# A change to a kernel

A Trainium2 kernel in raw Bass. Each change is traced through the code before it is run; then its result is given, and at the end why.

## The inputs

From the reference program:

~~~python
kernel_name = 'mk_macaron_d1_jaxref_r8_de7a00'
~~~

The reference program's inputs, by name, type and shape:

~~~text
L0_attn_x: float32 [8, 256, 128]
L0_attn_w_q: float32 [128, 128]
L0_attn_w_k: float32 [128, 128]
L0_attn_w_v: float32 [128, 128]
L0_attn_w_o: float32 [128, 128]
L0_ffn_Wg: float32 [128, 8]
L0_ffn_bg: float32 [8]
L0_ffn_W1: float32 [8, 128, 512]
L0_ffn_b1: float32 [8, 512]
L0_ffn_W2: float32 [8, 512, 128]
L0_ffn_b2: float32 [8, 128]
L0_ffn_gamma: float32 [128]
L0_ffn_beta: float32 [128]
~~~

## The kernel

This version passes the check below. Parts that the changes do not touch are left out, as marked.

~~~python
from contextlib import ExitStack
import concourse.bass as bass
import numpy as np
from concourse import mybir
F32 = mybir.dt.float32
F32R = mybir.dt.float32r
U32 = mybir.dt.uint32
ALU = mybir.AluOpType
ACT = mybir.ActivationFunctionType
AX = mybir.AxisListType
P = 128
BATCH, SEQ, D = 8, 256, 128
HEADS, HD = 16, 8
EXPERTS, HID = 8, 512
LN_EPS = 1e-5
TOKENS = BATCH * SEQ
TILES = TOKENS // P
GT = 4
GROUPS = TILES // GT
CH = HID // P
BT = SEQ // P
HG = 4
SLOT = P // HG
TU = 16
SU = 8
SCALE = HD ** -0.5
M0, M1 = 6, 7
STEPS = 8
MAX_BUF, EXP_BUF = 2, 1
EXP_BANK = 2 * MAX_BUF
PICKS, TABLES, PHASES = 2, 2, 2
PAIRS = TILES // 2
SLOTS = PICKS * TILES + EXPERTS - 1
EARLY = (9, 13)
FIRST_DONE = (17, 23)
EARLY_PAIRS = (4, 5)
# ... lines 37 to 43 stand in the diff
X_BANK, H_BANK, G_BANK, Y_BANK = 0, 1, 2, 3
SECOND_G = 5
ONE_G = 32
# ... lines 47 to 53 stand in the diff
GATE_STEPS = 5
CONSTS = dict(bg=EXPERTS, iota8=EXPERTS, iota=SLOTS, round=ORDERS, room=EXPERTS, step=ORDERS, prow=1,
              gamma=D, beta=D, eye=P, wg=EXPERTS, ones_at=1)
def unit_tiles(u):
    return (GT * u, GT) if u < FIRST_UNIT else (BT * (u - FIRST_UNIT), BT)
def unit_pairs(u):
    return (2 * u, 2 * u + 1) if u < FIRST_UNIT else (PAIRS + u - FIRST_UNIT,)
def pair_unit(q):
    return (q // 2, 2 * (q % 2)) if q < PAIRS else (FIRST_UNIT + q - PAIRS, 0)
def sum_before(u):
    return u if u < FIRST_UNIT else u + 1
def stats_before(u):
    return GT * min(u, FIRST_UNIT) + BT * max(0, u - FIRST_UNIT)
def turn_place(u):
    if u < FIRST_UNIT:
        return 4 + u % 2, 0
    return (7, 256) if u < FIRST_UNIT + 5 else (1, 0) if u == FIRST_UNIT + 5 else (4, 256)
def logits_place(u):
    if u < FIRST_UNIT:
        return 6, 0
    return (6, 256) if u < FIRST_UNIT + 5 else (2, 0) if u == FIRST_UNIT + 5 else (4, 0)
def rank_place(u):
    return (7, 0) if u < FIRST_UNIT else (0, 256) if u == FIRST_UNIT + 4 else (6, 256)
def total_place(k):
    return ((7, 64), (7, 64), (0, 320), (4, 64))[k]
def table_slots(k):
    early = EARLY[k // TABLES]
    return (0, early) if k % TABLES == 0 else (early, SLOTS - early)
def slot_group(phase, i):
    early = EARLY[phase]
    first, last = (0, early) if i < early else (early, SLOTS)
    start = i - (i - first) % 4
    return start, min(4, last - start)
def g_bank(n):
    s = n % SLOTS
    return G_BANK if s % 2 == 0 or (n < SLOTS and s >= ONE_G) else SECOND_G
def g_bank_before(n):
    earlier = [m for m in range(n) if g_bank(m) == g_bank(n)]
    return earlier[-1] + 1 if earlier else 0
def scattered_of(phase, blocks, s):
    return 16 * len(range(s, phase * SLOTS + blocks, YB))
class Steps:
    def __init__(self, base):
        self.base, self.n = base, 0
    def up(self):
# ... lines 99 to 102 left out
def build(nc, x, w1, w2, b, consts, rank_mats, ids, fill, watt, rope, sel, out):
    with ExitStack() as ctx:
# ... lines 105 to 108 left out
        ps = ctx.enter_context(nc.psum_tensor("ps", [P, 8, 512], F32))
        sorted_x = nc.dram_tensor("sorted_x", [SROWS, ROW], F32, kind="Internal").ap()
        expert_y = nc.dram_tensor("expert_y", [PICKS * TOKENS + SROWS, D], F32, kind="Internal").ap()
        x_tok = sb("x_tok", [P, TILES, D])
        w1_hi = sb("w1_hi", [P, EXPERTS, HID], F32R)
        w1_lo = sb("w1_lo", [P, EXPERTS, HID], F32R)
        w2_hl = sb("w2_hl", [P, EXPERTS, CH, 2, D], F32R)
        b_rows = sb("b_rows", [P, D], F32R)
        pick_r = sb("pick_r", [P, PB, P], F32R)
        const = sb("const", [P, sum(CONSTS.values())])
        at, named = 0, {}
# ... lines 120 to 128 left out
        ids_sb = sb("ids_sb", [P, PICKS, TILES], U32)
# ... lines 130 to 139 left out
        rows1 = sb("rows1", [P, TILES, 1 + ROW])
        rows2 = sb("rows2", [P, 3, 2, ROW])
# ... lines 142 to 145 left out
        xn = x_t[:, BT * D:2 * BT * D].rearrange("p (t d) -> p t d", t=BT)
        logits = sb("logits", [P, GT, EXPERTS])
        top = sb("top", [P, GT, 8])
        top_at = sb("top_at", [P, GT, 8], U32)
        top_f = sb("top_f", [P, GT, PICKS])
        gap = sb("gap", [P, TILES])
        e2 = sb("e2", [P, TILES])
        share = sb("share", [P, PICKS, TILES])
        picks = sb("picks", [P, 2, PICKS, GT, EXPERTS])
# ... lines 155 to 157 left out
        ranks = sb("ranks", [P, PICKS, GT, EXPERTS])
        place_f = sb("place_f", [P, PICKS, GT])
        place_at = sb("place_at", [P, 2, PICKS, GT], U32)
# ... lines 161 to 163 left out
        pads_at = sb("pads_at", [P, EXPERTS], U32)
        expert_of = sb("expert_of", [P, SLOTS], U32)
        row_of = sb("row_of", [P, SLOTS], U32)
# ... lines 167 to 175 left out
        y_got = sb("y_got", [P, 2, PICKS, BT, D])
# ... lines 177 to 181 left out
        key_u = spare[:, 544:544 + SLOTS].bitcast(U32)
        count_u, blocks_u = spare[:, 592:608].bitcast(U32), spare[:, 608:624].bitcast(U32)
        b_raw, tri_raw, base_raw = spare[:, 0:HID + D], spare[:, 640:640 + P], spare[:, 768:768 + EXPERTS]
# ... lines 185 to 192 left out
        x_rows = stage[:, 0:XB * ROW].rearrange("p (s n) -> p s n", s=XB)
# ... lines 194 to 197 left out
        y_end = stage[:, 4096:6144].rearrange("p (b k t d) -> p b k t d", b=BATCH // 2, k=PICKS, t=BT)
        bx = sb("bx", [P, 2, P], F32R)
        bx_hi, bx_lo = bx[:, 0, :], bx[:, 1, :]
        bg_hi = ring_hi[:, 2048:3072].rearrange("p (s c n) -> p s c n", s=2, c=CH)
        bg_lo = ring_hi[:, 3072:4096].rearrange("p (s c n) -> p s c n", s=2, c=CH)
        x_rows2 = arena[:, 2048:2048 + XB * ROW].rearrange("p (s n) -> p s n", s=XB)
        def x_row(n, cols):
            return (x_rows if n < SLOTS else x_rows2)[:, n % XB, cols]
# ... lines 206 to 227 left out
        consts_set, halved, const_split = sem("consts_set"), sem("halved"), sem("const_split")
# ... lines 229 to 243 left out
        bx_filled, bx_hi_done, bx_lo_done, picked, h_filled, g_done = (
            sem("bx_filled"), sem("bx_hi_done"), sem("bx_lo_done"), sem("picked"), sem("h_filled"), sem("g_done"))
# ... lines 246 to 267 left out
        def tiles(g, n=GT):
            return bass.ds(g * n, n)
        @block.sync
        def _(sp):
            row_regs = [sp.alloc_register(f"row{i}") for i in range(4)]
            pad_regs = [sp.alloc_register(f"pad_row{i}") for i in range(EXPERTS)]
            def write_padding():
                sp.wait_ge(sched, SCHED_AT[1] + 1)
                sp.load(pad_regs, pads_at[0:1, 0:EXPERTS])
                for e in range(EXPERTS):
                    row = sp.snap(pad_regs[e], min_val=0, max_val=EXPERTS * ROOM - P)
                    sp.dma_start(sorted_x[bass.ds(row, P), :], fill[e * ROOM:e * ROOM + P, :]).then_inc(padded, 16)
            def refill():
                for e in range(EXPERTS):
                    rows = slice(e * ROOM, (e + 1) * ROOM)
                    sp.dma_start(sorted_x[rows, :], fill[rows, :]).then_inc(refilled, 16)
# ... lines 284 to 288 left out
            def load_rows(phase, first, last):
                for i in range(first, last):
# ... lines 291 to 296 left out
                    row = sp.snap(row_regs[i - start], min_val=0, max_val=SROWS - P)
                    sp.dma_start(x_row(n, slice(0, ROW)), sorted_x[bass.ds(row, P), :])\
# ... lines 299 to 302 left out
            def load_y(dst, b):
                for k in range(PICKS):
                    first = k * TOKENS + b * SEQ
                    sp.dma_start(dst[:, k, :, :], expert_y[first:first + SEQ, :].rearrange("(t p) d -> p t d", p=P))\
# ... lines 307 to 318 left out
            dead = slice(EXPERTS * ROOM, SROWS)
            sp.dma_start(sorted_x[dead, :], fill[dead, :]).then_inc(padded, 16)
# ... lines 321 to 351 left out
            table_ready(3)
            load_rows(1, EARLY[1], FIRST_DONE[1] + XB)
            blocks_scattered(1, FIRST_DONE[1])
            load_y(y_got[:, 0, :, :, :], 0)
            load_y(y_got[:, 1, :, :, :], 1)
            load_rows(1, FIRST_DONE[1] + XB, 36)
            sp.wait_ge(x_done, BATCH + 1)
            load_y(y_got[:, 0, :, :, :], 2)
            load_rows(1, 36, 37)
            sp.wait_ge(x_done, BATCH + 2)
            load_y(y_got[:, 1, :, :, :], 3)
            load_rows(1, 37, SLOTS)
            for b in range(BATCH // 2):
                store(b)
            blocks_scattered(1, SLOTS)
            for b in range(BATCH // 2, BATCH):
                load_y(y_end[:, b - BATCH // 2, :, :, :], b)
            for b in range(BATCH // 2, BATCH):
                store(b)
            sp.wait_ge(stored, 16 * BATCH)
        @block.gpsimd
        def _(gp):
            def att_rstd(i):
                _, var_ready, rstd_ready = att_norm
                gp.wait_ge(var_ready, i + 1)
                gp.tensor_tensor(rstd[:, :], mv[:, :, 1], eps[:, 0:BT], ALU.add).then_inc(rstd_ready, 1)
                gp.wait_ge(rstd_ready, 2 * i + 1)
                gp.tensor_tensor(rstd[:, :], rstd[:, :], neg_half[:, 0:BT], ALU.pow).then_inc(rstd_ready, 1)
            def pre_rstd(u):
                first, many = unit_tiles(u)
                t = slice(first, first + many)
                gp.wait_ge(var_ready, u + 1)
                gp.tensor_tensor(frstd[:, t], fmv[:, t, 1], eps[:, 0:many], ALU.add).then_inc(rstd_ready, 1)
                gp.wait_ge(rstd_ready, 2 * u + 1)
                gp.tensor_tensor(frstd[:, t], frstd[:, t], neg_half[:, 0:many], ALU.pow).then_inc(rstd_ready, 1)
            def post_rstd_of(i):
                gp.wait_ge(post_var, i + 1)
                gp.tensor_tensor(prstd[:, i % 2, :], pmv[:, i % 2, :, 1], eps[:, 0:BT], ALU.add).then_inc(post_rstd, 1)
                gp.wait_ge(post_rstd, 2 * i + 1)
                gp.tensor_tensor(prstd[:, i % 2, :], prstd[:, i % 2, :], neg_half[:, 0:BT], ALU.pow)\
                    .then_inc(post_rstd, 1)
            def gate_exp(phase):
                gp.wait_ge(gap_ready, FIRST_UNIT if phase == 0 else UNITS)
                gp.tensor_tensor(e2[:, :], euler[:, :], gap[:, :], ALU.pow).then_inc(e2_ready, 1)
            def second_ids(q):
# ... lines 397 to 403 stand in the diff
                u, first = pair_unit(q)
                if q == PAIRS:
                    gp.wait_ge(refilled, 16 * EXPERTS)
                gp.wait_ge(ids_set, q + 2)
                gp.wait_ge(rows2_done, q + 1)
                gp.wait_ge(place_ready, u + 1)
                for t in ts:
                    at = first + t
                    gp.indirect_dma_start(
                        sorted_x, bass.IndirectOffsetOnAxis(ap=place_at[:, u % 2, 0, at:at + 1], axis=0),
                        rows1[:, 2 * r + t, 1:1 + ROW], None).then_inc(scattered[r], 16)
                    gp.indirect_dma_start(
                        sorted_x, bass.IndirectOffsetOnAxis(ap=place_at[:, u % 2, 1, at:at + 1], axis=0),
                        rows2[:, q % 3, t, :], None).then_inc(scattered[r], 16)
            def add_beta(phase, g):
                gp.wait_ge(ln_done, g + 1 if phase == 0 else FIRST_UNIT + 2 * g + 2)
                gp.tensor_tensor(x_tok[:, tiles(g), :], x_tok[:, tiles(g), :],
                                 bet.unsqueeze(1).broadcast_to([P, GT, D]), ALU.add).then_inc(beta_added, 1)
            def low_rotated(b, p):
                gp.wait_ge(rot_hi_done, b + 1)
                gp.tensor_tensor(rot_lo[:, p, :, :], rot, rot_hi[:, p, :, :].bitcast(F32),
                                 ALU.subtract).then_inc(rot_ready, 1)
# ... lines 426 to 432 stand in the diff
                    gate_exp(0)
                if i == 8:
                    gp.tensor_scalar(bet, bet, 0.5, None, ALU.mult).then_inc(halved, 1)
                    gp.tensor_scalar(gam, gam, 0.5, None, ALU.mult).then_inc(halved, 1)
                if i == 10:
                    gp.memset(arena[:, 0:2048], 1.0).then_inc(ones_set, 1)
                    gp.wait_ge(halved, 2)
                if 12 <= i < 12 + GROUPS:
                    add_beta(0, i - 12)
                if 21 <= i < 23:
                    post_rstd_of(i - 21)
                if i == 24:
                    att_rstd(0)
                if i == 26:
                    att_rstd(1)
                if i == 29:
                    low_rotated(0, 0)
                if i == 31:
                    low_rotated(1, 1)
            def beside_second(i):
                if i == 0:
                    second_ids(2 * PAIRS - 1)
                if i == 1:
                    pre_rstd(UNITS - 1)
                if 2 <= i < 4:
                    scatter(2 * PAIRS - 2, i - 2)
                if i == 5:
                    scatter(2 * PAIRS - 1, 0, 1)
                if i == 7:
                    gate_exp(1)
                if 13 <= i < 13 + GROUPS:
                    add_beta(1, i - 13)
                if 27 <= i < 37 and i % 3 == 0:
                    post_rstd_of(BATCH + (i - 27) // 3)
            def blocks(phase):
                for i in range(SLOTS):
                    scatter_y(phase * SLOTS + i)
                    if phase == 0:
                        beside_first(i)
                    else:
                        beside_second(i)
            def batch(b, p, norm, more):
                if b >= 2:
                    second_ids(PAIRS + b - 2)
                if b == BATCH - 1:
                    scatter(PAIRS + b - 3, 0, 1)
                elif b >= 3:
                    scatter(PAIRS + b - 3, 0)
                if b >= 1:
                    pre_rstd(FIRST_UNIT + b - 1)
                if more:
                    low_rotated(b + 2, p)
                if norm:
                    post_rstd_of(b + 3)
                    att_rstd(b + 3)
                if 3 <= b < BATCH - 1:
                    scatter(PAIRS + b - 3, 1)
            gp.memset(neg_half[:, :], -0.5).then_inc(consts_set, 1)
            gp.memset(euler[:, :], float(np.exp(1.0))).then_inc(consts_set, 1)
            gp.memset(eps[:, :], LN_EPS).then_inc(consts_set, 1)
            gp.memset(ones_r[:, :].bitcast(F32), 1.0).then_inc(consts_set, 1)
            gp.memset(b_rows[:, :].bitcast(F32), 0.0).then_inc(consts_set, 1)
            for r in range(2):
                gp.memset(members[:, r, 0:FRONT, :].bitcast(F32), 0.0).then_inc(consts_set, 1)
            gp.memset(prefix[:, :, 0:EXPERTS], 0.0).then_inc(consts_set, 1)
# ... lines 498 to 504 stand in the diff
            gp.wait_ge(consts_set, CONSTS_SET)
            pre_rstd(0)
            second_ids(0)
            second_ids(1)
            pre_rstd(1)
            second_ids(2)
            pre_rstd(2)
            scatter(0, 0, 1)
            pre_rstd(3)
            scatter(1, 0, 1)
            second_ids(3)
            scatter(2, 0, 1)
            second_ids(4)
            scatter(3, 0, 1)
            second_ids(5)
            scatter(4, 0, 1)
            second_ids(6)
            scatter(5, 0, 1)
            second_ids(7)
            scatter(6, 0, 1)
            scatter(7, 0, 1)
            blocks(0)
            post_rstd_of(2)
            att_rstd(2)
            for b in range(BATCH):
                batch(b, b % 2, b + 3 < BATCH, b + 2 < BATCH)
            second_ids(2 * PAIRS - 2)
            scatter(2 * PAIRS - 3, 0, 1)
            blocks(1)
            for b in range(BATCH // 2, BATCH):
                post_rstd_of(BATCH + b)
        @block.tensor
        def _(pe):
            expert_regs = [pe.alloc_register(f"pe_expert{i}") for i in range(4)]
            def pass3(out_ap, wh, wl, vh, vl, start=True, stop=True):
                pe.matmul(out_ap, wh, vh, start=start, stop=False)
                pe.matmul(out_ap, wh, vl, start=False, stop=False)
                return pe.matmul(out_ap, wl, vh, start=False, stop=stop)
            def keep_busy(bank, many):
                for _ in range(many):
                    pe.matmul(ps[:, bank, :], w1_hi[:, 0, 0:P], w1_hi[:, 0, :], start=True, stop=True)
            def ones_busy(bank, many):
                for _ in range(many):
                    pe.matmul(ps[:, bank, :].rearrange("p (c n) -> p c n", c=CH), ones_r[:, :],
                              ones_r[:, :].unsqueeze(1).broadcast_to([P, CH, P]), start=True, stop=True)
            def transpose_x(u):
# ... lines 551 to 555 left out
                for t in range(many):
                    mm = pe.transpose(ps[:, bank, col + t * P:col + (t + 1) * P], rows1[:, first + t, 0:D], ident)
# ... lines 558 to 599 left out
            def head():
                pe.wait_ge(consts_set, 4)
# ... lines 602 to 607 left out
                pe.wait_ge(consts_set, CONSTS_SET)
# ... lines 609 to 629 left out
            def turn_rows(n):
# ... lines 631 to 633 left out
                pe.transpose(ps[:, X_BANK, 0:P], x_row(n, slice(0, D)), ident).then_inc(bx_filled, 1)
            def up(n, e):
# ... lines 636 to 639 left out
                hi = w1_hi[:, bass.ds(e, 1), :].rearrange("p a n -> p (a n)")
                lo = w1_lo[:, bass.ds(e, 1), :].rearrange("p a n -> p (a n)")
                pe.matmul(o, bx_hi, hi, start=True, stop=False)
                pe.matmul(o, bx_hi, lo, start=False, stop=False)
                pe.matmul(o, bx_lo, hi, start=False, stop=True).then_inc(h_filled, 1)
# ... lines 645 to 654 left out
            def down(n, e):
# ... lines 656 to 659 left out
                both, one = ps[:, Y_BANK, 0:2 * D], ps[:, Y_BANK, 0:D]
                for c in range(CH):
                    w = w2_hl[:, bass.ds(e, 1), c, :, :].rearrange("p a h n -> p (a h n)")
                    w_hi = w2_hl[:, bass.ds(e, 1), c, 0, :].rearrange("p a n -> p (a n)")
# ... lines 664 to 671 left out
            def blocks(phase):
                n0 = phase * SLOTS
# ... lines 674 to 683 left out
                for s in range(SLOTS + 2):
                    if s == 0 and phase == 0:
                        pe.wait_ge(w_split, 5)
                        turn_rows(n0)
# ... lines 688 to 692 left out
                    if s < SLOTS:
                        up(n0 + s, experts[s])
                    if s + 1 < SLOTS:
                        turn_rows(n0 + s + 1)
# ... lines 697 to 700 left out
                    if 1 <= s <= SLOTS:
                        turn_g(n0 + s - 1)
                    if s >= 2:
                        down(n0 + s - 2, experts[s - 2])
# ... lines 705 to 726 left out
            def values(b, p, bank=M1):
                for t in range(BT):
                    rows = slice(t * P, (t + 1) * P)
# ... lines 730 to 739 left out
            def scores_part(p, u, gg, bank):
                pair, t, jp = u // 4, u // 2 % 2, (u + 1) % 2
                for jj in range(2):
                    r = slice(SLOT * (2 * jp + jj), SLOT * (2 * jp + jj + 1))
# ... lines 744 to 747 left out
            def scores_t_part(p, v, gg):
                pair, t, jp = v // 4, v // 2 % 2, v % 2
                g = 2 * pair + gg
                for jj in range(2):
                    r = slice(SLOT * (2 * jp + jj), SLOT * (2 * jp + jj + 1))
# ... lines 753 to 824 left out
            def project_out(b, bank=M0):
                pe.wait_ge(yt_ready, b + 1)
                for t in range(BT):
                    rows = slice(t * P, (t + 1) * P)
# ... lines 829 to 970 left out
                    pe.wait_ge(rank_steps, 2 * (u - 2) + 1)
                    turn_y(b, 1)
                if s == 2:
                    router(u - 1)
                    transpose_y(b, M1)
                if s == 4:
                    rank(u - 1)
                if s == 7:
                    rank(u)
                    totals(3)
            def amid_second(s):
                b = BATCH - 1
                u = FIRST_UNIT + b
                if s == 3:
                    project_out(b, M1)
                if s == 5:
                    pe.wait_ge(gate_steps, GATE_STEPS * (u - 1) + 1)
                    transpose_x(u)
                if s == 6:
                    router(u)
            def attention():
                pe.wait_ge(y_done, SLOTS)
                keep_busy(X_BANK, 5)
                first_scores(SU - 1)
                pe.wait_ge(qs_ready, 1)
                place(1, 1, 0, M1)
                pe.wait_ge(v_ready, 1)
                place(1, 1, 1, M0)
                for b in range(BATCH):
                    batch(b, b % 2, b > 0, b + 1 < BATCH, b + 2 < BATCH)
            pe.wait_ge(const_loaded, 32)
            head()
            blocks(0)
            attention()
            blocks(1)
        @block.scalar
        def _(act):
            def copy_x(u):
                bank, col = turn_place(u)
                wide = unit_tiles(u)[1] * P
                if u >= 1:
                    act.wait_ge(logits_filled, u)
                act.wait_ge(xt_filled, u + 1)
                act.activation(x_t[:, 0:wide], ps[:, bank, col:col + wide], ACT.Copy).then_inc(xt_copied, 1)
            def second_rows(q):
# ... lines 1016 to 1022 stand in the diff
                act.activation(w2_hl[:, e, :, 0, :], w_raw[:, 1, e, :].rearrange("p (c n) -> p c n", c=CH), ACT.Copy)\
                    .then_inc(w_hi_done, 1)
                act.wait_ge(w_folded, e + 1)
                act.activation(w1_hi[0:P - 1, e, :], ps[0:P - 1, e % 4, :], ACT.Copy).then_inc(w_hi_done, 1)
            def head():
                copy_x(0)
                second_rows(0)
                second_rows(1)
                copy_x(1)
                second_rows(2)
                act.wait_ge(b_loaded, 48)
                act.activation(b1_hi, b_raw[0:EXPERTS, 0:HID], ACT.Copy).then_inc(b1_steps, 1)
                for e in range(4):
                    split_high(e)
                copy_x(2)
                copy_x(3)
                split_high(4)
                split_high(5)
                second_rows(3)
                split_high(6)
                split_high(7)
                second_rows(4)
                second_rows(5)
            def rows_high(n):
# ... lines 1047 to 1053 stand in the diff
                    if i == table_slots(TABLES * phase + part)[0]:
                        act.wait_ge(sched_ready, TABLES * phase + part + 1)
                if n >= PB:
                    act.wait_ge(y_filled, n - PB + 1)
                act.activation(pick_r[:, n % PB, :], ones_r[:, :].bitcast(F32), ACT.Identity,
                               bias=mask[:, i:i + 1], scale=0.0).then_inc(picked, 1)
            def gelu(n):
                s = n % 2
                act.wait_ge(h_filled, n + 1)
                if n >= 2:
                    act.wait_ge(gt_filled, n - 1)
                act.activation(g_full[:, s, :], ps[:, H_BANK, :], ACT.Gelu).then_inc(g_done, 1)
            def g_high(n):
                s = n % 2
                act.wait_ge(gt_filled, n + 1)
                if n >= 2:
                    act.wait_ge(y_filled, n - 1)
                act.activation(bg_hi[:, s, :, :], ps[:, g_bank(n), :].rearrange("p (c n) -> p c n", c=CH), ACT.Copy)\
                    .then_inc(gt_hi_done, 1)
            def blocks(phase):
                n0 = phase * SLOTS
                if phase == 0:
                    rows_high(n0)
                    pick(n0)
                for s in range(SLOTS + 1):
                    if s < SLOTS:
                        gelu(n0 + s)
                    if s + 1 < SLOTS:
                        rows_high(n0 + s + 1)
                        pick(n0 + s + 1)
                    if s >= 1:
                        g_high(n0 + s - 1)
                    if phase == 0:
                        beside_first(s)
                    else:
                        beside_second(s)
                    if phase == 0 and s == SLOTS - 1:
                        act.activation(act_pad[:, :], neg_half[:, 0:1], ACT.Exp)
            def a_copy_x(b, p):
                act.wait_ge(a_xt_filled, b + 1)
                act.activation(ax_hi[:, p, :], ps[:, M1, 0:SEQ], ACT.Copy).then_inc(a_xhi_done, 1)
            def copy_values(b, p, bank=M1):
                act.wait_ge(v_filled, b + 1)
                act.activation(v4[:, p, :, :, 0:HD],
                               ps[:, bank, 0:SEQ].rearrange("p (t h c) -> p t h c", t=BT, h=HEADS),
                               ACT.Copy).then_inc(v_ready, 1)
# ... lines 1100 to 1103 left out
            def copy_shifted(b, pair, bank=M0):
                act.wait_ge(qs_filled, 2 * b + pair + 1)
                act.activation(qs4[:, 2 * pair:2 * pair + 2, :],
                               ps[:, bank, :].rearrange("p (g n) -> p g n", g=2), ACT.Copy).then_inc(qs_ready, 1)
# ... lines 1108 to 1112 left out
            def copy_weighed(b, pair):
                act.wait_ge(pv_filled, 2 * b + pair + 1)
                act.activation(y4[:, 2 * pair:2 * pair + 2, :],
                               ps[:, M0 + pair, :].rearrange("p (g n) -> p g n", g=2), ACT.Copy).then_inc(y4_ready, 1)
            def copy_y(b, bank=M0):
                act.wait_ge(yt_filled, b + 1)
                act.activation(yt_hi, ps[:, bank, 0:SEQ], ACT.Copy).then_inc(ythi_done, 1)
# ... lines 1120 to 1157 left out
            def split_sel(half):
                act.wait_ge(att_loaded, 32)
                act.activation(sel_r[:, 2 * half:2 * half + 2, :, :].rearrange("p a g m -> p (a g m)"),
                               sel_raw[:, 1024 * half:1024 * half + 1024], ACT.Copy).then_inc(att_split, 1)
            def split_wa():
                act.wait_ge(att_loaded, 32)
                act.activation(wa_hi[:, :, :].rearrange("p a m -> p (a m)"), wa_raw, ACT.Copy).then_inc(att_split, 1)
# ... lines 1165 to 1214 left out
            act.dma_start(spare[:, HID + D:HID + D + P + EXPERTS + P], rank_mats).then_inc(b_loaded, 16)
            act.dma_start(b_raw[0:EXPERTS, :], b).then_inc(b_loaded, 16)
            act.dma_start(b_raw[SLOT:SLOT + EXPERTS, :], b).then_inc(b_loaded, 16)
            act.wait_ge(consts_set, 3)
# ... lines 1219 to 1226 left out
        def _(vec):
# ... lines 1228 to 1236 left out
            def norm_apply(dst, src, count, norm, i):
# ... lines 1238 to 1240 left out
                for t in range(count):
                    last = vec.tensor_scalar(dst(t), src(t), mv[:, t, 0:1], rstd[:, t:t + 1],
                                             ALU.subtract, ALU.mult)
# ... lines 1244 to 1257 left out
            def pre_apply(u):
# ... lines 1259 to 1261 left out
                for t in range(first, first + many):
                    op = vec.tensor_scalar(rows1[:, t, 0:D], x_tok[:, t, :], fmv[:, t, 0:1], frstd[:, t:t + 1],
                                           ALU.subtract, ALU.mult)
# ... lines 1265 to 1273 left out
            def gating(u):
# ... lines 1275 to 1283 left out
                vec.tensor_tensor(gap[:, first:first + many], top[:, 0:many, 1], top[:, 0:many, 0], ALU.subtract)\
# ... lines 1285 to 1289 left out
                vec.tensor_copy(top_f[:, 0:many, :], top_at[:, 0:many, 0:PICKS]).then_inc(gate_steps, at.up())
                vec.wait_ge(gate_steps, at.now())
                for k in range(PICKS):
# ... lines 1293 to 1308 left out
            def placing(u):
# ... lines 1310 to 1313 left out
                vec.tensor_tensor(ranks[:, :, 0:many, :], picks[:, u % 2, :, 0:many, :],
                                  rank.unsqueeze(1).broadcast_to([P, PICKS, many, EXPERTS]), ALU.mult)\
                    .then_inc(rank_steps, 1)
                vec.wait_ge(rank_steps, 2 * u + 1)
                for k in range(PICKS):
# ... lines 1319 to 1325 left out
            def rank_blocks(k):
# ... lines 1327 to 1332 left out
                own, front = slice(EXPERTS, EXPERTS + ORDERS), EXPERTS
# ... lines 1334 to 1354 left out
                vec.tensor_tensor(one[:, own], z[:, EXPERTS:EXPERTS + ORDERS], z[:, 0:ORDERS], ALU.subtract)\
                    .then_inc(sched, at.up())
                vec.tensor_tensor(jump[:, 0:ORDERS - 1], z[:, 1:ORDERS], z[:, EXPERTS:EXPERTS + ORDERS - 1],
                                  ALU.subtract)
# ... lines 1359 to 1374 left out
            def list_blocks(k, first_part=True, last_part=True):
                phase, part = k // TABLES, k % TABLES
                first, many = table_slots(k)
                slots = slice(first, first + many)
# ... lines 1379 to 1381 left out
                own, front = slice(EXPERTS, EXPERTS + ORDERS), EXPERTS
# ... lines 1383 to 1412 left out
                if part == 0:
# ... lines 1414 to 1416 left out
                    vec.tensor_tensor(taken_by[:, :], taken[:, own], taken[:, front - 1:front - 1 + ORDERS],
                                      ALU.subtract).then_inc(sched, at.up())
# ... lines 1419 to 1429 left out
            def split_low(e):
                vec.wait_ge(w_hi_done, 2 * e + 2)
                vec.tensor_tensor(w1_lo[0:P - 1, e, :], ps[0:P - 1, e % 4, :], w1_hi[0:P - 1, e, :].bitcast(F32),
                                  ALU.subtract)
                vec.tensor_tensor(w2_hl[:, e, :, 1, :], w_raw[:, 1, e, :].rearrange("p (c n) -> p c n", c=CH),
                                  w2_hl[:, e, :, 0, :].bitcast(F32), ALU.subtract).then_inc(w_split, 1)
            def split_b():
                hi, lo, own = slice(0, EXPERTS), slice(SLOT, SLOT + EXPERTS), slice(HID, HID + D)
                vec.wait_ge(consts_set, CONSTS_SET)
# ... lines 1439 to 1441 left out
                vec.tensor_tensor(b1_lo, b_raw[hi, 0:HID], b1_hi.bitcast(F32), ALU.subtract).then_inc(b1_steps, 1)
                vec.wait_ge(b_steps, 2)
                vec.tensor_tensor(b_rows[lo, :], b_raw[lo, own], b_rows[lo, :].bitcast(F32), ALU.subtract)\
                    .then_inc(b_steps, 1)
            def head():
                pre_stats(0)
                pre_stats(1)
                pre_apply(0)
                pre_stats(2)
                pre_apply(1)
                vec.wait_ge(b_loaded, 48)
                vec.tensor_copy(ident_r[:, :], ident).then_inc(const_split, 1)
                vec.tensor_copy(tri_r[:, :], tri_raw).then_inc(const_split, 1)
                vec.tensor_copy(base_r[:, 0, :], base_raw).then_inc(const_split, 1)
                vec.wait_ge(consts_set, CONSTS_SET)
                logits_of(0)
                gating(0)
                add_chosen(0)
                logits_of(1)
                placing(0)
                pre_stats(3)
                gating(1)
                add_chosen(1)
                split_b()
                placing(1)
                vec.wait_ge(b_steps, 3)
                vec.wait_ge(b1_steps, 2)
                pre_apply(2)
                pre_apply(3)
                rank_blocks(0)
                list_blocks(0)
                split_low(0)
                logits_of(2)
                gating(2)
                split_low(1)
                add_chosen(2)
                split_low(2)
                logits_of(3)
                split_low(3)
                gating(3)
                split_low(4)
                add_chosen(3)
                split_low(5)
                placing(2)
                split_low(6)
                placing(3)
# ... lines 1488 to 1494 stand in the diff
                vec.wait_ge(gt_hi_done, n + 1)
                vec.tensor_tensor(bg_lo[:, s, :, :].rearrange("p c n -> p (c n)"), ps[:, g_bank(n), :],
                                  bg_hi[:, s, :, :].rearrange("p c n -> p (c n)").bitcast(F32), ALU.subtract)\
                    .then_inc(gt_lo_done, 1)
            def y_out(n):
                vec.wait_ge(y_filled, n + 1)
                if n >= YB:
                    vec.wait_ge(y_scattered[n % YB], 16 * (n // YB))
                vec.tensor_reduce(y_rows[:, n % YB, :], ps[:, Y_BANK, 0:2 * D].rearrange("p (h d) -> p d h", h=2),
                                  AX.X, ALU.add)\
                    .then_inc(y_done, 1)
            def blocks(phase):
                n0 = phase * SLOTS
                rows_low(n0)
# ... lines 1509 to 1518 stand in the diff
                        beside_second(s)
            def low_wa():
                vec.wait_ge(att_split, 3)
                vec.tensor_tensor(wa_lo[:, :, :].rearrange("p a m -> p (a m)"), wa_raw,
                                  wa_hi[:, :, :].rearrange("p a m -> p (a m)").bitcast(F32), ALU.subtract)\
                    .then_inc(att_split, 1)
            def combine(i, sum_part=True, apply_part=True, stats_part=None):
                phase, b = i // BATCH, i % BATCH
                at_end = phase == 1 and b >= BATCH // 2
                stats_part = sum_part if stats_part is None else stats_part
                got = y_end[:, b - BATCH // 2, :, :, :] if at_end else y_got[:, b % 2, :, :, :]
                if sum_part:
                    vec.wait_ge(y_loaded[b], 32 * (phase + 1))
                    vec.wait_ge(share_steps, 3 * phase + 3)
                    for k in range(PICKS):
                        for t in range(BT):
                            c = b * BT + t
                            old = rows1[:, c, 0:D] if k == 0 else got[:, 0, t, :]
                            op = vec.scalar_tensor_tensor(got[:, 0, t, :], got[:, k, t, :], share[:, k, c:c + 1], old,
                                                          ALU.mult, ALU.add)
                        op.then_inc(sums, 1)
                        if k == 0:
                            vec.wait_ge(sums, 3 * i + 1)
                if stats_part:
                    vec.wait_ge(sums, 3 * i + 2)
                    for t in range(BT):
                        op = vec.bn_stats(pstats[:, i % 2, t, :], got[:, 0, t, :])
                    op.then_inc(sums, 1)
                    vec.wait_ge(sums, 3 * i + 3)
                    if i >= 2:
                        vec.wait_ge(x_done, i - 1)
                    vec.memset(pads[:, 2:3], 0.0)
                    for t in range(BT):
                        op = vec.bn_aggr(pmv[:, i % 2, t, :], pstats[:, i % 2, t, :])
                    op.then_inc(post_var, 1)
                if apply_part:
                    vec.wait_ge(post_var, i + 1)
                    vec.wait_ge(post_rstd, 2 * i + 2)
                    vec.wait_ge(halved, 2)
                    for t in range(BT):
                        op = vec.scalar_tensor_tensor(got[:, 1, t, :], got[:, 0, t, :], pmv[:, i % 2, t, 0:1], gam,
                                                      ALU.subtract, ALU.mult)
                    op.then_inc(post_steps, 1)
                    vec.wait_ge(post_steps, i + 1)
                    vec.wait_ge(beta_added, GROUPS * phase + b // 2 + 1)
# ... lines 1564 to 1574 left out
            def a_low_x(b, p):
                vec.wait_ge(a_xhi_done, b + 1)
                vec.tensor_tensor(ax_lo[:, p, :], ps[:, M1, 0:SEQ], ax_hi[:, p, :].bitcast(F32),
                                  ALU.subtract).then_inc(a_xlo_done, 1)
# ... lines 1579 to 1615 left out
            def low_y(b, bank=M0):
                vec.wait_ge(ythi_done, b + 1)
                vec.tensor_tensor(yt_lo, ps[:, bank, 0:SEQ], yt_hi.bitcast(F32), ALU.subtract).then_inc(yt_ready, 1)
# ... lines 1619 to 1754 left out
                    list_blocks(3, last_part=False)
                if s == 9:
                    list_blocks(3, first_part=False)
                if s == 13:
                    shares(1)
                if 28 <= s < 40:
                    i = BATCH + (s - 28) // 3
                    part = (s - 28) % 3
                    combine(i, sum_part=part == 0, stats_part=part == 1, apply_part=part == 2)
            def attention():
                maxima(0, SU - 1)
                negate(0, 1)
                for b in range(BATCH):
                    batch(b, b % 2, b > 0, b + 1 < BATCH, b + 2 < BATCH, b + 3 < BATCH)
            vec.sem_inc(max_done, MAX_BUF)
            vec.sem_inc(att_done, 1)
            vec.wait_ge(const_loaded, 32)
            head()
            blocks(0)
            attention()
            blocks(1)
            first = BATCH + BATCH // 2
            combine(first, apply_part=False)
            combine(first + 1, apply_part=False)
            combine(first, sum_part=False)
            combine(first + 2, apply_part=False)
            combine(first + 1, sum_part=False)
            combine(first + 3, apply_part=False)
            combine(first + 2, sum_part=False)
            combine(first + 3, sum_part=False)
def shape_constants():
    pair = np.arange(HD // 2, dtype=np.float32)
    angle = np.power(np.float32(10000.0), np.float32(2.0) * pair / np.float32(HD)).astype(np.float32)
    theta = (np.arange(SEQ, dtype=np.float32)[:, None] * angle[None, :]).astype(np.float32)
    cos, sin = np.cos(theta).astype(np.float32), np.sin(theta).astype(np.float32)
    rope = np.zeros((P, 2, SEQ), np.float32)
    for c in range(P):
        rope[c, 0] = cos[:, c % HD // 2]
        rope[c, 1] = sin[:, c % HD // 2] * (1 if c % 2 else -1)
    sel = np.zeros((P, 4, HG, P), np.float32)
    parts = ((0, 2), (1,), (0, 1), (2,))
    for kind, eights in enumerate(parts):
        for h in range(HEADS):
            g, j = h // 4, h % 4
            for r in eights:
                for c in range(HD):
# ... lines 1801 to 1807 stand in the diff
    rank_mats[1:, P + EXPERTS:-1] = np.eye(P - 1)
    rank_mats[0, P + EXPERTS:-1] = -1.0
    return dict(rope=rope, sel=sel.reshape(P, -1), ids=ids, fill=fill.view(np.float32), rank_mats=rank_mats)
def fixed_columns():
    eight = np.arange(EXPERTS, dtype=np.float32)
    i = np.arange(SLOTS, dtype=np.float32)
    first = (KEY + TILES + 1) * np.tile(eight, 2)
    after = np.append(first[1:], KEY * (EXPERTS - 1) + EXPERTS * (TILES + 1))
    rounding = np.repeat(np.array([P - 1, 0], np.float32), EXPERTS)
    ones_at = np.zeros((P, 1), np.float32)
    ones_at[24::SLOT] = 1.0
    prow = np.full((P, 1), -1.0, np.float32)
    prow[0:EXPERTS, 0] = prow[SLOT:SLOT + EXPERTS, 0] = eight
    return dict(iota8=eight, iota=i, round=rounding, room=eight * ROOM, step=(after - first).astype(np.float32), prow=prow, eye=np.eye(P, dtype=np.float32), ones_at=ones_at)
def kernel(L0_attn_x, L0_attn_w_q, L0_attn_w_k, L0_attn_w_v, L0_attn_w_o, L0_ffn_Wg, L0_ffn_bg, L0_ffn_W1,
           L0_ffn_b1, L0_ffn_W2, L0_ffn_b2, L0_ffn_gamma, L0_ffn_beta):
    import concourse.bacc as bacc
    from concourse.bass_utils import run_bass_kernel_spmd
    swap = np.arange(P).reshape(-1, 2)[:, ::-1].reshape(-1)
    wq, wk, wv, wo = (np.asarray(w) for w in (L0_attn_w_q, L0_attn_w_k, L0_attn_w_v, L0_attn_w_o))
    w1, w2 = np.asarray(L0_ffn_W1), np.asarray(L0_ffn_W2)
    columns = dict(fixed_columns(), bg=L0_ffn_bg, gamma=L0_ffn_gamma, beta=L0_ffn_beta, wg=L0_ffn_Wg)
    arrays = dict(
        x=np.asarray(L0_attn_x).reshape(TILES, P, D),
        w1=w1.transpose(1, 0, 2),
        w2=w2.reshape(EXPERTS, CH, P, D).transpose(2, 0, 1, 3).reshape(P, EXPERTS, HID),
        b=np.concatenate([np.asarray(L0_ffn_b1), np.asarray(L0_ffn_b2)], axis=1),
        consts=np.concatenate([np.broadcast_to(np.asarray(columns[n]), (P, width)) for n, width in CONSTS.items()],
                              axis=1),
        watt=np.stack([wq.T, wk.T, wq[swap].T, wk[swap].T, wv.T, wo.T], axis=1).reshape(P, 6 * P),
        **shape_constants(),
    )
    arrays = {n: np.ascontiguousarray(a) for n, a in arrays.items()}
    nc = bacc.Bacc("TRN2", target_bir_lowering=False, num_devices=1)
    args = {n: nc.dram_tensor(n, a.shape, mybir.dt.from_np(a.dtype), kind="ExternalInput").ap()
            for n, a in arrays.items()}
    args["out"] = nc.dram_tensor("out", (TILES, P, D), F32, kind="ExternalOutput").ap()
    build(nc, **args)
    result = run_bass_kernel_spmd(nc, [arrays], core_ids=[0])
    return result.results[0]["out"].reshape(BATCH, SEQ, D)
~~~

## The check

Each version is built for the chip and then run in the instruction-level simulator with its race detector on. The run must end, and the outputs must be finite and agree with the reference within bounds. A version can fail by a data race, a semaphore race, a deadlock, NaN or inf, wrong values, a read of memory that it has not written, or a refusal by the build. The simulator fills memory that was never written with NaN and refuses most reads of bytes that still belong to an earlier tile.

## Change 1, to the kernel above

~~~diff
--- before.py
+++ after.py
@@ -37,7 +37,7 @@
 ROOM = TILES * P + P
 SPARE = (EXPERTS - 1) * P
 SROWS = EXPERTS * ROOM + SPARE
-ROW = D + 1
+ROW = D
 KEY = 256
 ORDERS = 2 * EXPERTS
 XB, YB, PB = 8, 4, 4
@@ -47,7 +47,7 @@
 FIRST_UNIT = GROUPS
 UNITS = FIRST_UNIT + BATCH
 FRONT = GT - 1
-CONSTS_SET = 12
+CONSTS_SET = 13
 SCHED_STEPS = (23, 20, 23, 19)
 SCHED_FRONT = (12, 11)
 SCHED_AT = tuple(sum(SCHED_STEPS[:k]) for k in range(4))
@@ -397,7 +397,7 @@
                 r = q % PAIRS
                 if q >= 3:
                     gp.wait_ge(scattered[(q - 3) % PAIRS], 16 * 4 * ((q - 3) // PAIRS + 1))
-                gp.tensor_copy(rows2[:, q % 3, :, D:D + 1].bitcast(U32),
+                gp.tensor_copy(rows2[:, q % 3, :, D - 1:D].bitcast(U32),
                                ids_sb[:, 1, 2 * r:2 * r + 2].unsqueeze(2)).then_inc(ids_set, 1)
             def scatter(q, *ts):
                 r = q % PAIRS
@@ -426,7 +426,7 @@
             def scatter_y(n):
                 gp.wait_ge(y_done, n + 1)
                 gp.indirect_dma_start(
-                    expert_y, bass.IndirectOffsetOnAxis(ap=x_row(n, slice(D, D + 1)).bitcast(U32), axis=0),
+                    expert_y, bass.IndirectOffsetOnAxis(ap=x_row(n, slice(D - 1, D)).bitcast(U32), axis=0),
                     y_rows[:, n % YB, :], None).then_inc(y_scattered[n % YB], 16)
             def beside_first(i):
                 if i == 6:
@@ -498,7 +498,8 @@
             for u in (0, FIRST_UNIT):
                 gp.memset(chosen[:, sum_before(u), :].bitcast(F32), 0.0).then_inc(consts_set, 1)
             gp.memset(order[:, 0, 0:EXPERTS], 0.0).then_inc(consts_set, 1)
-            gp.memset(rows1[:, :, D:D + 1], 1.0).then_inc(consts_set, 1)
+            gp.memset(bx[:, 0, :].bitcast(F32), 1.0).then_inc(consts_set, 1)
+            gp.memset(bx[:, 1, :].bitcast(F32), 0.0).then_inc(consts_set, 1)
             gp.memset(shift.bitcast(F32), 0.0).then_inc(shift_zeroed, 1)
             gp.wait_ge(const_loaded, 32)
             gp.tensor_copy(rows1[:, :, ROW:ROW + 1].bitcast(U32), ids_sb[:, 0, :].unsqueeze(2)).then_inc(ids_set, 1)
@@ -1016,7 +1017,7 @@
                 r = q % PAIRS
                 act.wait_ge(ln_done, pair_unit(q)[0] + 1)
                 act.wait_ge(ids_set, q + 2)
-                act.activation(rows2[:, q % 3, :, 0:D], rows1[:, 2 * r:2 * r + 2, 1:1 + D], ACT.Copy)\
+                act.activation(rows2[:, q % 3, :, 0:D - 1], rows1[:, 2 * r:2 * r + 2, 1:D], ACT.Copy)\
                     .then_inc(rows2_done, 1)
             def split_high(e):
                 act.wait_ge(w_loaded[e], 32)
@@ -1047,7 +1048,7 @@
                 act.wait_ge(bx_filled, n + 1)
                 if n >= 1:
                     act.wait_ge(h_filled, n)
-                act.activation(bx_hi, ps[:, X_BANK, 0:P], ACT.Copy).then_inc(bx_hi_done, 1)
+                act.activation(bx_hi[0:P - 1, :], ps[0:P - 1, X_BANK, 0:P], ACT.Copy).then_inc(bx_hi_done, 1)
             def pick(n):
                 phase, i = n // SLOTS, n % SLOTS
                 for part in range(TABLES):
@@ -1488,7 +1489,8 @@
                 split_low(7)
             def rows_low(n):
                 vec.wait_ge(bx_hi_done, n + 1)
-                vec.tensor_tensor(bx_lo, ps[:, X_BANK, 0:P], bx_hi.bitcast(F32), ALU.subtract)\
+                vec.tensor_tensor(bx_lo[0:P - 1, :], ps[0:P - 1, X_BANK, 0:P], bx_hi[0:P - 1, :].bitcast(F32),
+                                  ALU.subtract)\
                     .then_inc(bx_lo_done, 1)
             def g_low(n):
                 s = n % 2
@@ -1509,10 +1511,10 @@
                 for s in range(SLOTS + 2):
                     if s + 1 < SLOTS:
                         rows_low(n0 + s + 1)
+                    if s >= 2:
+                        y_out(n0 + s - 2)
                     if 1 <= s <= SLOTS:
                         g_low(n0 + s - 1)
-                    if s >= 2:
-                        y_out(n0 + s - 2)
                     if phase == 0:
                         beside_first(s)
                     else:
@@ -1801,7 +1803,7 @@
                     sel[HD * h + c, kind, g, SLOT * j + HD * r + c] = 1.0
     ids = np.arange(PICKS * TOKENS, dtype=np.uint32).reshape(PICKS, TILES, P).transpose(2, 0, 1)
     fill = np.zeros((SROWS, ROW), np.uint32)
-    fill[:, D] = PICKS * TOKENS + np.arange(SROWS)
+    fill[:, D - 1] = PICKS * TOKENS + np.arange(SROWS)
     rank_mats = np.zeros((P, P + EXPERTS + P), np.float32)
     rank_mats[:, 0:P] = np.arange(P)[:, None] < np.arange(P)[None, :]
     rank_mats[0, P:P + EXPERTS] = np.arange(EXPERTS, dtype=np.float32) * ROOM
~~~

### Trace

1. The diff, hunk by hunk.
- `ROW` goes from 129 to 128: `sorted_x`, `rows1` [P,16,129], `rows2`, `x_rows`, `x_rows2`, `fill`.
- `CONSTS_SET` goes from 12 to 13.
- `second_ids` writes column 127 of `rows2`.
- `scatter_y` takes its index from column 127 of the x row.
- The memset of `rows1[:, :, D:D+1]` goes; memsets of `bx` halves to 1.0 and 0.0 come.
- `second_rows` copies 127 columns.
- `rows_high` and `rows_low` touch partitions 0 to 126 of `X_BANK` and `bx`.
- Vector `blocks`: `y_out(n0 + s - 2)` moves before `g_low(n0 + s - 1)`.
- `fill` ids move to column 127.

2. Row layout. Earlier, `rows1[:, t, 1:1 + ROW]` was columns 1 to 129: x1..x127, the constant 1.0 (column 128), the id (129). Now it is columns 1 to 128: x1..x127 and the id, since the unchanged `gp.tensor_copy(rows1[:, :, ROW:ROW + 1]...)` writes column 128. Does the id overwrite normalised data? `pre_apply` writes `rows1[:, t, 0:D]`, columns 0 to 127, and combine and transpose_x also stay in 0:D. Column 128 belongs to the id alone. Closed by the slices.

3. Second picks. `rows2[:, q % 3, :, 0:D - 1]` receives `rows1[..., 1:D]`, 127 columns on both sides; the id fills column 127. Together they are the 128 columns sent. `scatter` waits `ids_set >= q + 2` and `rows2_done >= q + 1`, so both writers have completed. Reuse of the three slots is held by `scattered[(q - 3) % PAIRS]` at 64 per earlier round (four scatters per pair), unchanged. First-pick rows need the `rows1` id copy: it is the first `ids_set` increment, and `ids_set >= 2` covers it for q = 0.

4. Fill and read-back. `fill[:, D - 1]` holds ids from 4096 upwards for SROWS = 8·2176 + 896 = 18304 rows, last 22399. `expert_y` has 4096 + 18304 = 22400 rows, so the index stays in bounds. `scatter_y` reads column 127 of `x_row`, exactly where rows from all three sources put the id. `sorted_x` and `fill` use the same `ROW`, and `load_rows` moves `slice(0, ROW)`. The SBUF views shrink, so nothing grows into a neighbour.

5. Does the id disturb the transposed block? `pe.transpose(ps[:, X_BANK, 0:P], x_row(n, slice(0, D)), ident)` now carries id bits in column 127, which land on PSUM partition 127. As fp32 they are tiny finite subnormals (id 0 is zero), never NaN. `rows_high` and `rows_low` read `ps[0:P - 1, ...]`, so partition 127 is never consumed.

6. The bias row. `bx_hi` partition 127 must be 1.0 for the weight row 127, and `bx_lo` partition 127 must be 0. The folded weights are written as `w1_hi[0:P - 1, e, :]` and `w1_lo[0:P - 1, e, :]`, which matches x1..x127 on rows 0 to 126. The lines giving row 127 of the weights are left out, but the diff leaves them alone, and the old column 127 of the row was the 1.0. Padding rows had 0 there and now get the bias; their results go to their own ids at 4096 or above, outside the 0 to 4095 rows that `load_y` reads. Harmless.

7. Who orders the `bx` memsets before the first use? GpSimd counts: neg_half, euler, eps, ones_r, b_rows make 5; two `members` make 7; prefix 8; two `chosen` 10; order 11; two `bx` 13. The constant is right. PE `head` waits `consts_set >= CONSTS_SET` before `blocks(0)`, so `turn_rows(0)` and its `bx_filled` increment come after the memsets. `rows_high(0)` waits `bx_filled >= 1`, and `rows_low(0)` waits `bx_hi_done >= 1`. So Scalar and Vector writes follow the memsets through that chain, and PE reads follow its own wait. The intermediate waits for 3 and 4 still name the same first memsets.

8. Does partition 127 survive to block 77? Both per-block writers cover 0:127 only; `bx` has its own `sb` allocation, and the printed lines show no other writer. Some attention lines are left out; the named views `bx_hi` and `bx_lo` appear only in the blocks.

9. Legality. The memsets are on GpSimd into SBUF through `.bitcast(F32)`, the form already used for `ones_r` and `members`, and 1.0 and 0.0 need no rounding. Scalar and Vector operands start at partition 0 with 127 partitions, reading fp32 PSUM. Vector takes one PSUM and one SBUF input, which respects the Trainium skill's PSUM page rule of at most one PSUM tensor input on VectorE.

10. The reordered Vector loop. SLOTS = 39. At s, Vector now does `rows_low(s+1)`, `y_out(s-2)`, `g_low(s-1)`. `y_out(s-2)` waits `y_filled >= s-1`, raised by `down(s-2)`, which PE issues in its trip s after `up(s)`, `turn_rows(s+1)` and `turn_g(s-1)`. Does any of these need `g_low(s-1)`, now behind `y_out`?
- s = 2: `down(0)` needs `bg_lo` of 0, made by `g_low(0)` at s = 1. `up(2)` needs `rows_low(2)`, made at s = 1. `turn_g(1)` uses bank 5, block 0 bank 2.
- s = 34: `turn_g(33)` goes to bank 2, and `g_bank_before(33)` is 33, so at most it needs `g_low(32)`, done in trip 33.
- s = 40: `y_out(38)` needs `g_low(38)`, done at s = 39.
No cycle follows.

11. Other engines under the new order. Scalar `g_high(s-1)` waits `gt_filled >= s` and `y_filled >= s-2`, neither from `g_low(s-1)`. `y_out(n)` waits `y_scattered[n % YB]` at 16·(n // 4): GpSimd `scatter_y(n-4)` needs `y_done` n-3, raised four trips back. `y_out` already preceded the `beside` calls, so those orders stand. `bg_lo` slot reuse: `g_low(n)` follows `gt_hi_done >= n+1`, and Scalar's `g_high(n)` waited `y_filled >= n-1`, so `down(n-2)` has finished reading the slot. Each wait moves later, and none is lost.

12. Weighing. Riskiest is the persistent 1.0 row in `bx`; it is closed by PE's `consts_set >= 13` followed by `bx_filled`, and by the 0:127 limits of both writers. Layout, ids and the Vector order agree in every traced trip. Residual doubt lies only in unprinted lines. The forecast is a pass.

Verdict before the run: it passes the check (chance of passing: 88 in 100).

### Result

The version passed the check. It also gave the right result on a Trainium2 chip.

## Why change 1 passed

A near version failed with a data race:

~~~text
RaceCondition: Serialization hazard (Pool instruction with Q7 core 6 writing SBUF partitions 96-111 then Pool instruction with Q7 core 0 writing SBUF partitions 96-111): the earlier instruction is Pool instruction #15 and engine Pool is only synchronized with Pool instructions through #4 when the current instruction issues; two Q7 cores both reading, or both writing, the same 16 SBUF partitions at the same time can corrupt data and hang the Pool engine (seen on trn2 hardware). Make the Pool engine wait for the earlier instruction's completion before it issues the current one.
Earlier instruction:
[cut]
~~~

From that version to this one:

~~~diff
--- before.py
+++ after.py
@@ -499,6 +499,6 @@
                 gp.memset(chosen[:, sum_before(u), :].bitcast(F32), 0.0).then_inc(consts_set, 1)
             gp.memset(order[:, 0, 0:EXPERTS], 0.0).then_inc(consts_set, 1)
-            gp.memset(bx[96:P, 0, :].bitcast(F32), 1.0).then_inc(consts_set, 1)
-            gp.memset(bx[96:P, 1, :].bitcast(F32), 0.0).then_inc(consts_set, 1)
+            gp.memset(bx[:, 0, :].bitcast(F32), 1.0).then_inc(consts_set, 1)
+            gp.memset(bx[:, 1, :].bitcast(F32), 0.0).then_inc(consts_set, 1)
             gp.memset(shift.bitcast(F32), 0.0).then_inc(shift_zeroed, 1)
             gp.wait_ge(const_loaded, 32)
~~~

The edge that could most easily have broken is the preset of `bx`. Only partition 127 must keep 1.0 and 0.0, because Scalar and Vector now write `0:P - 1`, so a memset of just the last partitions is tempting. The near version did that with `bx[96:P, 0, :]` and `bx[96:P, 1, :]`.

The deciding rule agrees with the message: a Pool instruction's Q7 cores are counted from its operand's start partition, and two cores must not write the same 16 partitions at once. Started at 96, core 0 writes 96-111. A whole-height Pool instruction before it uses core 6 there. The message has Pool synchronized only through #4 while #15 is still open. The printed message names neither line, but the two versions differ only in the `bx` memsets, so the current instruction is one of the two `bx[96:P` memsets.

This version writes `gp.memset(bx[:, 0, :].bitcast(F32), 1.0)` and its twin from partition 0. Core 6 then serves 96-111 in both instructions, and each core takes its own shares in order, as the Trainium skill's GPSIMD page describes. No added wait is needed between these memsets.

The values are held by PE's wait on `CONSTS_SET`, 13, before the blocks, and by both block writers stopping at partition 126.

The trace in hindsight. Step 7 decided the data side: its recount, 5 + 2 + 1 + 2 + 1 + 2 = 13, agrees with the printed increments. Step 8 adds that both block writers leave partition 127 alone. A printed sentence is false: step 11 ends with "Each wait moves later", but only the wait of `g_low` moves later. The waits of `y_out` on `y_filled` and `y_scattered` now come earlier in Vector's order, before `g_low(s-1)`, and that is why step 10 had to look for a cycle.

The trace left a gap: step 9 checked the memsets for memory, form and rounding, but not which Q7 core serves which partitions. That is the hazard the near version met, so the pass was reached without closing it.

Step 10 rested on left-out lines, the waits inside `turn_g` and `down`; step 6 on the unprinted weight row 127; step 8 on the unprinted attention lines. The pass settles those doubts for the checked run, and the separate chip run gave the right result.

To carry over. When a change adds a Pool instruction on part of the partitions, count its Q7 cores from the operand's start partition and compare them with the cores of earlier Pool instructions still unsynchronized on the same 16 partitions.
